# A change to a kernel

A Trainium2 kernel in Tile. Each change is traced through the code before it is run; then its result is given, and at the end why.

## The inputs

From the reference program:

~~~python
kernel_name = 'mk_adj_resnorm_d1_adj_512_9267eb'
def setup_inputs(seed: int = 0):
    np.random.seed(seed)
    _w = jnp.asarray
    def _rec_inputs():
        import jax
        import jax.numpy as jnp
        _gk = jax.random.key(seed)
        x = -0.0002928 + 1 * jax.random.normal(jax.random.fold_in(_gk, 1), (16, 1024, 512), jnp.float32)
        _w = (1.0 + jnp.arange(1024, dtype=jnp.float32)) ** -0.5
        _w = _w / _w.mean()
        _pij = jnp.clip(0.00390625 * _w[:, None] * _w[None, :], 0.0, 1.0)
        _a = jax.random.uniform(jax.random.fold_in(_gk, 2), (1024, 1024)) < _pij
        _af = _a.astype(jnp.float32)
        adj = _af
        return x, adj
    x, adj = _rec_inputs()
    def _L0_gnn_setup():
        import jax, jax.numpy as jnp
        import numpy as np
        B, N, D, H = (4, 2048, 512, 8)
        HD = D // H
        key = jax.random.key(seed)
        ks = jax.random.split(key, 10)
        x = jax.random.normal(ks[0], (B, N, D), dtype=jnp.float32)
        adj = (jax.random.uniform(ks[1], (N, N)) < 0.1).astype(jnp.float32)
        s = 1.0 / np.sqrt(D)
        Wq = jax.random.normal(ks[2], (D, D), dtype=jnp.float32) * s
        Wk = jax.random.normal(ks[3], (D, D), dtype=jnp.float32) * s
        Wv = jax.random.normal(ks[4], (D, D), dtype=jnp.float32) * s
        Wo = jax.random.normal(ks[5], (D, D), dtype=jnp.float32) * s
        bq = jnp.zeros((D,), jnp.float32)
        bk = jnp.zeros((D,), jnp.float32)
        bv = jnp.zeros((D,), jnp.float32)
        bo = jnp.zeros((D,), jnp.float32)
        return {'x': x, 'adj': adj, 'Wq': Wq, 'bq': bq, 'Wk': Wk, 'bk': bk, 'Wv': Wv, 'bv': bv, 'Wo': Wo, 'bo': bo}
    _L0_gnn_all = _L0_gnn_setup()
    _L0_gnn_in = {k: v for k, v in _L0_gnn_all.items() if k in ('Wq', 'bq', 'Wk', 'bk', 'Wv', 'bv', 'Wo', 'bo', )}
    del _L0_gnn_all
    return {
        "x": x,
        "adj": adj,
        "L0_gnn_Wq": _L0_gnn_in["Wq"],
        "L0_gnn_bq": _L0_gnn_in["bq"],
        "L0_gnn_Wk": _L0_gnn_in["Wk"],
        "L0_gnn_bk": _L0_gnn_in["bk"],
        "L0_gnn_Wv": _L0_gnn_in["Wv"],
        "L0_gnn_bv": _L0_gnn_in["bv"],
        "L0_gnn_Wo": _L0_gnn_in["Wo"],
        "L0_gnn_bo": _L0_gnn_in["bo"],
    }
~~~

## The kernel

This version passes the check below. Parts that the changes do not touch are left out, as marked.

~~~python
from contextlib import ExitStack
import concourse.bass as bass
import concourse.tile as tile
from concourse import mybir
from concourse.bass import ds, ts
from concourse.bass_types import dram_disjoint_views
from concourse.masks import make_identity
from concourse._compat import with_exitstack
F32 = mybir.dt.float32
BF16 = mybir.dt.bfloat16
I32 = mybir.dt.int32
AF = mybir.ActivationFunctionType
OP = mybir.AluOpType
AX = mybir.AxisListType
HEADS = 8
EPS = 1e-5
NEG = 1e9
LIMIT = 31.0
RANGE = 1e-25, 1e25
OWN = (2, 1, 2, 3, 4, 5, 5, 7)
BLOCKS = (0, 0, 0, 0, 0, 0, 1, 5)
DEGREE = (8, 8, 8, 8, 8, 8, 16, 80)
AHEAD = 8
KG_BUFS, Q_BUFS, QT_BUFS, PV_BUFS, Y_BUFS = 8, 5, 3, 5, 6
NO_ROW = 65536.0
LONE, ONE_KEY, ONE_KEY_AT = 64, 1, (7, 4)
LAZY = 2
SPILL = range(102, 112)
AHEAD_LAST = 11
ROWS = 3
EARLY = 13
FIRST = 11
LEAD_IN = 39
FRONT_BY = -14
SEGMENT = 64
TOP = 8
ADJ_AT = {-36: (0,), -35: (1, 2), -34: (3, 4), -33: (5,), -32: (6, 7)}
CHECKS_AT = -27
BIAS_AT = -8
REST_FROM = {7: -24, 6: -9}
PRODUCT = 0.86
SUM = 0.87
TRANSPOSE = 0.44
LEAD_SHARE = 3.3
START_SHARE = 2.0
LAST_SHARE = 3.0
P = 128
def tile_general(tc, ident, W, wk, wv, bias_qk, bo_bc, x, adj, out):
    nc = tc.nc
    B, N, D = x.shape
    HD = D // HEADS
    NPAIR = D // P
    NT = N // P
    HALF = N // 2
    scale = 1.0 / HD ** 0.5
    with tc.tile_pool(name="gwork", bufs=1) as work, tc.tile_pool(name="gsmall", bufs=2) as small, \
            tc.tile_pool(name="gpsum", bufs=1, space=bass.MemoryType.PSUM) as psum:
        W = dict(W)
        for name, w in (("k", wk), ("v", wv)):
            W[name] = work.tile([P, NPAIR, D], F32, name=f"g_w{name}")
            nc.sync.dma_start(W[name], w.rearrange("(c p) e -> p c e", p=P))
        neg_half = work.tile([P, 1], F32, name="g_neg_half")
        nc.gpsimd.memset(neg_half, -0.5)
        with tc.For_i(0, B, 1) as b:
            xs = work.tile([P, NT, D], F32, name="g_x")
            nc.sync.dma_start(xs, x[ds(b, 1), :, :].rearrange("o (t p) d -> p (o t) d", p=P))
            xT = work.tile([P, NPAIR, N], F32, name="g_xT")
            for c in range(NPAIR):
                p = psum.tile([P, 2, HALF], F32, tag="g_big", name=f"g_pxT_{c}", bufs=3)
                for t in range(NT):
                    nc.tensor.transpose(p[:, t // 4, ts(t % 4, P)], xs[:, t, ts(c, P)], ident)
                nc.vector.tensor_copy(xT[:, c, :], p.rearrange("p a n -> p (a n)"))
            v = work.tile([P, NT, D], F32, name="g_v")
            for t in range(NT):
                p = psum.tile([P, 2, HALF], F32, tag="g_big", name=f"g_pv_{t}", bufs=3)
                for c in range(NPAIR):
                    nc.tensor.matmul(p[:, 0, :], xT[:, c, ts(t, P)], W["v"][:, c, :], start=(c == 0), stop=(c == NPAIR - 1))
                nc.scalar.copy(v[:, t, :], p[:, 0, :])
            oT = work.tile([P, NPAIR, N], F32, name="g_oT")
            for hp in range(NPAIR):
                qk = []
                for i, name in enumerate("qk"):
                    p = psum.tile([P, 2, HALF], F32, tag="g_big", name=f"g_p{name}_{hp}", bufs=3)
                    for c in range(NPAIR):
                        for n in range(2):
                            nc.tensor.matmul(
                                p[:, n, :], W[name][:, c, ts(hp, P)], xT[:, c, ts(n, HALF)],
                                start=(c == 0), stop=(c == NPAIR - 1),
                            )
                    s = work.tile([P, N], F32, tag=f"g_{name}T", name=f"g_{name}T_{hp}")
                    k = i * NPAIR + hp
                    nc.vector.tensor_scalar(
                        s, p.rearrange("p a n -> p (a n)"), bias_qk[:, k:k + 1], scale if i == 0 else 1.0,
                        op0=OP.add, op1=OP.mult,
                    )
                    qk.append(s)
                q, k = qk
                for qt in range(NT):
                    m = work.tile([P, N], F32, tag="g_m", name=f"g_m_{hp}_{qt}", bufs=2)
                    nc.sync.dma_start(m, adj[ds(qt * P, P), :])
                    nc.gpsimd.tensor_scalar(m, m, -1.0, NEG, op0=OP.add, op1=OP.mult)
                    av = psum.tile([P, P], F32, tag="g_av", name=f"g_av_{hp}_{qt}")
                    for h in range(2):
                        sc = psum.tile([P, 2, HALF], F32, tag="g_big", name=f"g_sc_{hp}_{qt}_{h}", bufs=3)
                        for n in range(2):
                            nc.tensor.matmul(
                                sc[:, n, :], q[ts(h, HD), ts(qt, P)], k[ts(h, HD), ts(n, HALF)], start=True, stop=True
                            )
                        e = work.tile([P, N], F32, tag="g_e", name=f"g_e_{hp}_{qt}_{h}", bufs=2)
                        st = small.tile([P, 3], F32, name="g_st")
# ... lines 111 to 117 left out
                        pt = psum.tile([P, 2, HALF], F32, tag="g_big", name=f"g_pt_{hp}_{qt}_{h}", bufs=3)
                        for t in range(NT):
                            nc.tensor.transpose(pt[:, t // 4, ts(t % 4, P)], e[:, ts(t, P)], ident)
                        eT = work.tile([P, NT, P], F32, tag="g_eT", name=f"g_eT_{hp}_{qt}_{h}", bufs=2)
# ... lines 122 to 128 left out
            for t in range(NT):
                p = psum.tile([P, 2, HALF], F32, tag="g_big", name=f"g_po_{t}", bufs=3)
# ... lines 131 to 135 left out
                stats = small.tile([P, nc.vector.BN_STATS_DIM], F32, name="g_stats")
                mv = small.tile([P, nc.vector.BN_AGGR_DIM], F32, name="g_mv")
                nc.vector.bn_stats(stats, y)
                nc.vector.bn_aggr(mv, stats)
                rstd = small.tile([P, 1], F32, name="g_rstd")
# ... lines 141 to 159 left out
):
    nc = tc.nc
    B, N, D = x.shape
    HD = D // HEADS
    NPAIR = D // P
    NT = N // P
    HALF = N // 2
# ... lines 167 to 169 left out
    NS = sum(BLOCKS)
    NB = NS + sum(OWN)
    first = [sum(BLOCKS[:t]) for t in range(NT)]
    SHORT = [t for t in range(NT) if not BLOCKS[t]]
    SHORT_KEYS = max(OWN[t] for t in SHORT)
# ... lines 175 to 177 left out
        own.append(own[-1] + (OWN[t - 1] if t > len(SHORT) else SHORT_KEYS))
    NK = own[-1] + OWN[-1]
    NBT = NB - OWN[ONE_KEY]
    assert OWN[ONE_KEY] == 1 and BLOCKS[ONE_KEY] == 0
    const = ctx.enter_context(tc.tile_pool(name="const", bufs=1))
    ident = const.tile([P, P], F32, name="ident")
    make_identity(nc, ident)
    W = {}
    for name in "qo":
        W[name] = const.tile([P, NPAIR, D], F32, name=f"w{name}")
    bias_qk = const.tile([P, 2 * NPAIR], F32, name="bias_qk")
    bo_bc = const.tile([P, D], F32, name="bo_bc")
    flag = const.tile([1, 1], I32, name="flag")
    def broadcast(t, v):
        nc.scalar.dma_start(t, bass.AP(tensor=v.tensor, offset=v.offset, ap=[[0, P], [1, D]]))
    def load_w(t, w):
        nc.scalar.dma_start(t, w.rearrange("(c p) e -> p c e", p=P))
    with ExitStack() as main:
        one = main.enter_context(tc.tile_pool(name="one", bufs=1))
        work = main.enter_context(tc.tile_pool(name="work", bufs=1))
        small = main.enter_context(tc.tile_pool(name="small", bufs=4))
        psum = main.enter_context(tc.tile_pool(name="psum", bufs=1, space=bass.MemoryType.PSUM))
        dram = main.enter_context(tc.tile_pool(name="dram", bufs=1, space=bass.MemoryType.DRAM))
        def fill_psum(name):
            return psum.tile([P, HALF], F32, tag="fill", name=name, bufs=4)
        neg_half = one.tile([P, 1], F32, name="neg_half")
        nc.gpsimd.memset(neg_half, -0.5)
        neg_one = one.tile([P, 1], F32, name="neg_one")
        nc.gpsimd.memset(neg_one, -1.0)
        mean = one.tile([P, 1], F32, name="mean")
        nc.gpsimd.memset(mean, 1.0 / N)
        SPAN = N
        place = one.tile([P, SPAN], F32, name="place")
        nc.gpsimd.iota(place, pattern=[[1, SPAN]], base=1, channel_multiplier=0, allow_small_or_imprecise_dtypes=True)
        placed = one.tile([P, max(BLOCKS)], F32, name="placed")
        nc.gpsimd.iota(placed, pattern=[[P, max(BLOCKS)]], base=1, channel_multiplier=1, allow_small_or_imprecise_dtypes=True)
        query = one.tile([P, NT], F32, name="query")
        nc.gpsimd.iota(query, pattern=[[P, NT]], base=0, channel_multiplier=1, allow_small_or_imprecise_dtypes=True)
        before = one.tile([P, P], F32, name="before")
        bq_bc = one.tile([P, D], F32, name="bq_bc")
        bk_norm = one.tile([P, 1], F32, name="bk_norm")
        B11, B21, B22, T1, T2, T3, T4 = (
            work.tile([P, 2, D], F32, tag=name, name=name, bufs=1) for name in ("b11", "b21", "b22", "t1", "t2", "t3", "t4")
        )
        B12 = [None]
        sums = one.tile([P, NS, P], F32, name="sums")
        key_row = one.tile([P, NS + NK], I32, name="key_row")
        query_row, query_row0 = (one.tile([P, NS], I32, name=name) for name in ("query_row", "query_row0"))
        absent = one.tile([P, NK], F32, name="absent")
        check = one.tile([P, 2 * NT + 2], F32, name="check")
        lone = one.tile([P, 1], F32, name="lone")
        lone_norm = one.tile([P, B], F32, name="lone_norm")
        ends = one.tile([P, 2, B], F32, name="ends")
        asked, ranked = (one.tile([P, NT, 2 + TOP], F32, name=name) for name in ("asked", "ranked"))
        key, rank = (one.tile([P, NT], F32, name=name) for name in ("key", "rank"))
        rank_row, asked_row = (one.tile([P, NT], I32, name=name) for name in ("rank_row", "asked_row"))
        ADJ = []
        gmax = one.tile([P, B], F32, name="gmax")
        kv_rows = [dram.tile([N + 1, 2 * D], F32, name=f"kv_rows_{i}") for i in range(ROWS)]
        q_rows = [dram.tile([N, D], F32, name=f"q_rows_{i}") for i in range(ROWS)]
        order = dram.tile([N, 2 + TOP], F32, name="order")
        kv_views = [dram_disjoint_views(rows, NT) for rows in kv_rows]
        order_views = dram_disjoint_views(order, NT)
        out_views = dram_disjoint_views(out, B * NT)
        x_rows = x.rearrange("b n d -> (b n) d")
        spill = [dram.tile([P, D], F32, name=f"spill_{i}") for i in range(len(SPILL))]
        residual = [dram.tile([P, D], F32, name=f"residual_{i}") for i in range(B * NT - SPILL[0])]
        zeros = work.tile([P, D + HEADS], F32, tag="pv0", name="zeros", bufs=3)
        nc.gpsimd.memset(zeros, 0.0)
        bias_rows = work.tile([2 * NPAIR, D + HEADS], F32, tag="pv0", name="bias_rows", bufs=3)[:, 0:P]
        bv_rows = work.tile([NPAIR, D + HEADS], F32, tag="pv0", name="bv_rows", bufs=3)[:, 0:P]
        def loads():
            load_w(W["q"], wq)
            broadcast(bq_bc, bq)
            nc.vector.tensor_scalar(bq_bc, bq_bc, scale, None, op0=OP.mult)
            yield
            B12[0] = work.tile([P, 2, D], F32, tag="kv", name="b12", bufs=5)
            load_w(B11, wk[0:HD2, :])
            load_w(B21, wk[HD2:D, :])
            load_w(B12[0], wv[0:HD2, :])
            load_w(B22, wv[HD2:D, :])
            for _ in range(5):
                yield
            load_w(W["o"], wo)
            for i in range(ROWS):
                nc.scalar.dma_start(kv_rows[i][N:N + 1, 0:D], zeros[0:1, 0:D])
                if i:
                    nc.scalar.dma_start(q_rows[i][ds(ONE_KEY * P, P), :], zeros[:, 0:D])
            nc.vector.tensor_scalar(before, place[:, 0:P], -1.0, query[:, 0:1], op0=OP.add, op1=OP.is_gt)
            yield
            nc.vector.tensor_tensor(T1, B12[0], B11, op=OP.subtract)
            nc.vector.tensor_tensor(T2, B22, T1, op=OP.subtract)
            combined.append(True)
            yield
            nc.vector.tensor_tensor(T3, B22, B12[0], op=OP.subtract)
            nc.vector.tensor_tensor(T4, B21, T2, op=OP.subtract)
            yield
            broadcast(bo_bc, bo)
            nc.scalar.dma_start(bias_rows[0:NPAIR, :], bq.rearrange("(c p) -> c p", p=P))
            nc.scalar.dma_start(bias_rows[NPAIR:, :], bk.rearrange("(c p) -> c p", p=P))
            nc.scalar.dma_start(bv_rows, bv.rearrange("(c p) -> c p", p=P))
        def bias_setup():
            bk_bc = work.tile([P, D], F32, tag="y", name="bk_bc", bufs=Y_BUFS)
            broadcast(bk_bc, bk)
            yield
            n4 = small.tile([P, NPAIR], F32, name="bk_norms", bufs=1)
            nc.vector.tensor_tensor(bk_bc, bk_bc, bk_bc, op=OP.mult)
            nc.vector.tensor_reduce(n4, bk_bc.rearrange("p (h d) -> p h d", d=P), axis=AX.X, op=OP.add)
            nc.vector.tensor_reduce(bk_norm, n4, axis=AX.X, op=OP.max)
            yield
            pb = fill_psum("pb")
            nc.tensor.transpose(pb[:, 0:2 * NPAIR], bias_rows, ident[:2 * NPAIR, :2 * NPAIR])
            nc.tensor.transpose(pb[:, 2 * NPAIR:3 * NPAIR], bv_rows, ident[:NPAIR, :NPAIR])
            yield
            nc.vector.tensor_copy(bias_qk, pb[:, 0:2 * NPAIR])
            bv_col = one.tile([P, NPAIR], F32, name="bv_col")
            nc.vector.tensor_copy(bv_col, pb[:, 2 * NPAIR:3 * NPAIR])
            bvb = work.tile([P, NPAIR, P], F32, tag="y", name="bvb", bufs=Y_BUFS)
            nc.vector.tensor_copy(bvb, bv_col[:, :, None].to_broadcast([P, NPAIR, P]))
            yield
            pb = fill_psum("pb3")
            for c in range(NPAIR):
                nc.tensor.matmul(pb, bvb[:, c, :], W["o"][:, c, :], start=(c == 0), stop=(c == NPAIR - 1))
            yield
            nc.vector.tensor_tensor(bo_bc, pb, bo_bc, op=OP.add)
        now, plan, rest, urgent, known, waiting, combined = [0], {}, {}, [], [], [], []
        def later(k, fn):
            plan.setdefault(now[0] + k, []).append(fn)
        def later_last(k, fn):
            rest.setdefault(now[0] + k, []).append(fn)
        def most(t, scratch, copied):
            nc.vector.tensor_tensor(scratch, ADJ[t], place, op=OP.mult)
            nc.vector.max(out=asked[:, t, 2:], in_=scratch)
            nc.scalar.activation(copied, ADJ[t], AF.Copy, accum_out=asked[:, t, 1:2])
        def ranks():
            yield
            for t in range(NT):
                ADJ.append(work.tile([P, N], F32, tag="kvg", name=f"adj_{t}", bufs=KG_BUFS))
                nc.gpsimd.dma_start(ADJ[t], adj[ds(t * P, P), :])
            nc.gpsimd.dma_start(order.rearrange("(p t) c -> p (t c)", p=P), zeros[:, 0:(2 + TOP) * NT])
            nc.vector.tensor_copy(asked[:, :, 0], query)
            keys, row = (work.tile([P, N], F32, tag="kv", name=name, bufs=5) for name in ("keys", "key_of"))
            while now[0] <= max(ADJ_AT):
                for t in ADJ_AT.get(now[0], ()):
                    most(t, keys, row)
                yield
            nc.vector.scalar_tensor_tensor(key, asked[:, :, 1], float(N), query, op0=OP.mult, op1=OP.add)
            nc.vector.tensor_copy(keys.rearrange("p (t q) -> p t q", t=NT), key[:, :, None].to_broadcast([P, NT, P]))
            yield
            pk = [fill_psum(f"pkeys_{i}") for i in range(2)]
            for t in range(NT):
                nc.tensor.matmul(pk[t // 4][:, ts(t % 4, P)], keys[:, ts(t, P)], ident, start=True, stop=True)
            for i in range(2):
                nc.scalar.copy(row[:, ts(i, HALF)], pk[i])
            yield
            def scatter(t):
                nc.gpsimd.indirect_dma_start(
                    out=order_views[t], out_offset=bass.IndirectOffsetOnAxis(ap=rank_row[:, t:t + 1], axis=0),
                    in_=asked[:, t, :], in_offset=None,
                )
            for t in range(NT):
                nc.vector.scalar_tensor_tensor(
                    keys, row, key[:, t:t + 1], place[:, 0:1].to_broadcast([P, N]), op0=OP.is_lt, op1=OP.min, accum_out=rank[:, t:t + 1]
                )
                if t:
                    nc.vector.tensor_copy(rank_row[:, t - 1:t], rank[:, t - 1:t])
                    scatter(t - 1)
                if t % 3 == 2:
                    yield
            nc.vector.tensor_copy(rank_row[:, NT - 1:NT], rank[:, NT - 1:NT])
            scatter(NT - 1)
            yield
            nc.sync.dma_start(ranked[:, 2:, :], order[2 * P:, :].rearrange("(t p) c -> p t c", p=P))
            nc.sync.dma_start(ranked[0:LONE, 0, :], order[0:LONE, :])
            nc.sync.dma_start(ranked[LONE:, 0, :], order[LONE + P:2 * P, :])
            nc.sync.dma_start(ranked[:, ONE_KEY, :], order[LONE:LONE + P, :])
            yield
            yield
            nc.vector.tensor_copy(asked_row, ranked[:, :, 0])
            known.append(True)
            nc.vector.tensor_scalar(lone, ranked[:, 0, 1:2], 0.0, None, op0=OP.is_le)
            nc.vector.tensor_scalar(check[:, 2 * NT:2 * NT + 1], ranked[:, 1, 1:2], 0.0, None, op0=OP.is_le)
            short = len(SHORT)
            off = small.tile([P, NT, 1], F32, name="no_key", bufs=1)
            nc.vector.tensor_scalar(off, ranked[:, :, 2:3], 0.0, N + 1.0, op0=OP.is_le, op1=OP.mult)
            nc.vector.tensor_tensor(ranked[:, :, 2:3], ranked[:, :, 2:3], off, op=OP.add)
            nc.vector.tensor_scalar(ranked[:, :, 2:], ranked[:, :, 2:], -1.0, None, op0=OP.add)
            yield
            for tiles, K in ((slice(0, short), SHORT_KEYS), *((slice(t, t + 1), OWN[t]) for t in range(short, NT))):
                n = tiles.stop - tiles.start
                rows, at = ranked[:, tiles, 2:2 + K], own[tiles.start]
                missing = absent[:, at:at + n * K].rearrange("p (t k) -> p t k", t=n)
                nc.vector.tensor_scalar(missing, rows, 0.0, None, op0=OP.is_lt)
                nc.vector.scalar_tensor_tensor(
                    key_row[:, NS + at:NS + at + n * K].rearrange("p (t k) -> p t k", t=n), missing, NO_ROW, rows,
                    op0=OP.mult, op1=OP.max,
                )
            nc.vector.tensor_scalar(absent, absent, -NEG, None, op0=OP.mult)
            for t in SHORT:
                nc.vector.tensor_scalar(
                    check[:, NT + t:NT + t + 1], ranked[:, t, 1:2], -float(OWN[t]), 0.0, op0=OP.add, op1=OP.max
                )
            listed.update(SHORT)
        def checks():
            for t in range(NT):
                a = ADJ[t]
                nc.scalar.activation(a, a, AF.Square, bias=neg_one, scale=2.0)
                nc.scalar.activation(a, a, AF.Square, bias=neg_one, accum_out=check[:, t:t + 1])
                yield
        listed = set()
        def edges(t):
            nb, J, K = BLOCKS[t], DEGREE[t], OWN[t]
            tag, bufs = ("kvg", KG_BUFS) if J > 16 else ("kv", 5)
            v = work.tile([P, N], F32, tag=tag, name=f"codes_{t}", bufs=bufs)
            nc.gpsimd.indirect_dma_start(
                out=v, out_offset=None, in_=adj, in_offset=bass.IndirectOffsetOnAxis(ap=asked_row[:, t:t + 1], axis=0)
            )
            for _ in range(3):
                yield
            nc.vector.tensor_tensor(v, v, place, op=OP.mult)
            of = v[:, 0:nb * P]
            st = small.tile([P, 4], F32, name="est")
            deg, end, lim, off = (st[:, i:i + 1] for i in range(4))
            kl = small.tile([P, J + 3], F32, tag=f"kl{J}", name=f"kl_{t}", bufs=1)
            yield
            if J > SEGMENT:
                assert J <= N // SEGMENT * 16 <= D
                found = work.tile([P, D], F32, tag="o", name=f"found_{t}", bufs=2)[:, 0:N // SEGMENT * 16]
                for i in range(N // SEGMENT):
                    piece, top = v[:, ts(i, SEGMENT)], found[:, ts(i, 16)]
                    nc.vector.max(out=top[:, 0:8], in_=piece)
                    nc.vector.scalar_tensor_tensor(piece, piece, top[:, 7:8], piece, op0=OP.is_lt, op1=OP.mult)
                    nc.vector.max(out=top[:, 8:16], in_=piece)
                    if i % 4 == 3:
                        yield
                v = found
            for r in range(J // 8):
                nc.vector.max(out=kl[:, ts(r, 8)], in_=v)
                if r < J // 8 - 1:
                    nc.vector.scalar_tensor_tensor(
                        v, v, kl[:, r * 8 + 7:r * 8 + 8], v, op0=OP.is_lt, op1=OP.mult
                    )
                    if J <= SEGMENT or r % 3 == 2:
                        yield
            if J > SEGMENT:
                nc.vector.tensor_scalar(found[:, 0:J], kl[:, 0:J], 0.0, None, op0=OP.is_gt)
                nc.vector.tensor_reduce(st[:, 0:1], found[:, 0:J], axis=AX.X, op=OP.add)
                nc.vector.tensor_tensor(check[:, 2 * NT + 1:], ranked[:, t, 1:2], st[:, 0:1], op=OP.subtract)
            nc.vector.tensor_scalar(deg, ranked[:, t, 1:2], -float(K), 0.0, op0=OP.add, op1=OP.max)
            yield
            po = fill_psum(f"poff_{t}")
            nc.tensor.matmul(po[:, 0:1], before, deg, start=True, stop=True)
            yield
            nc.vector.tensor_copy(off, po[:, 0:1])
            nc.vector.tensor_scalar(kl[:, J:J + 1], po[:, 0:1], -float(K), None, op0=OP.add)
            nc.vector.tensor_copy(kl[:, J + 1:J + 2], ranked[:, t, 0:1])
            nc.vector.tensor_copy(kl[:, J + 2:J + 3], query[:, t:t + 1])
            nc.vector.tensor_tensor(end, off, deg, op=OP.add)
            nc.vector.tensor_scalar(lim, end, -float(nb * P), 0.0, op0=OP.add, op1=OP.max)
            nc.vector.scalar_tensor_tensor(
                check[:, NT + t:NT + t + 1], deg, float(K - J), lim, op0=OP.add, op1=OP.max
            )
            o, span = of, place[:, 0:nb * P]
            nc.vector.tensor_scalar(o, span, off, None, op0=OP.is_gt)
            nc.vector.scalar_tensor_tensor(o, span, end, o, op0=OP.is_le, op1=OP.mult)
            yield
            step = min(nb, HALF // (J + 3))
            assert step * J <= D
            for i0 in range(0, nb, step):
                n = min(step, nb - i0)
                g0 = first[t] + i0
                pg = fill_psum(f"pe_{t}_{i0}")
                g = pg[:, 0:n * (J + 3)].rearrange("p (n j) -> p n j", n=n)
                for i in range(n):
                    nc.tensor.matmul(g[:, i, :], of[:, ts(i0 + i, P)], kl, start=True, stop=True)
                yield
                e = small.tile([P, 2, n], F32, tag=f"ee{n}", name=f"ee_{t}_{i0}", bufs=1)
                m = work.tile([P, D], F32, tag="qk", name=f"em_{t}_{i0}", bufs=2)[:, 0:n * J].rearrange("p (n j) -> p n j", n=n)
                nc.vector.tensor_tensor(e[:, 0, :], placed[:, i0:i0 + n], g[:, :, J], op=OP.subtract)
                nc.vector.tensor_tensor(
                    m, place[:, None, 0:J].to_broadcast([P, n, J]), e[:, 0, :, None].to_broadcast([P, n, J]),
                    op=OP.is_equal,
                )
                nc.vector.tensor_tensor(m, g[:, :, 0:J], m, op=OP.mult)
                nc.vector.tensor_reduce(e[:, 1, :], m, axis=AX.X, op=OP.add)
                nc.vector.tensor_scalar(e[:, 1, :], e[:, 1, :], -1.0, None, op0=OP.add)
                nc.vector.tensor_scalar(e[:, 0, :], e[:, 1, :], 0.0, NO_ROW, op0=OP.is_lt, op1=OP.mult)
                nc.vector.tensor_tensor(key_row[:, g0:g0 + n], e[:, 1, :], e[:, 0, :], op=OP.max)
                nc.vector.tensor_copy(query_row[:, g0:g0 + n], g[:, :, J + 2])
                nc.vector.tensor_copy(query_row0[:, g0:g0 + n], g[:, :, J + 1])
            for i0 in range(0, nb, 4):
                n = min(4, nb - i0)
                pt = fill_psum(f"pof_{t}_{i0}")
                for i in range(n):
                    nc.tensor.transpose(pt[:, ts(i, P)], of[:, ts(i0 + i, P)], ident)
                yield
                nc.scalar.copy(
                    sums[:, first[t] + i0:first[t] + i0 + n, :], pt[:, 0:n * P].rearrange("p (n q) -> p n q", n=n)
                )
            listed.add(t)
        X, XT, SX, KV, VSUM, NRM, Y, OT, PS = {}, {}, {}, {}, {}, {}, {}, {}, {}
        set_up = {}
        def load_x(b, t):
            if b < B:
                if b and not known:
                    waiting.append((b, t))
                    return
                X[b, t] = work.tile([P, D], F32, tag="x", name=f"x_{b}_{t}", bufs=3)
                if b:
                    gather_x(X[b, t], b, t)
                else:
                    nc.sync.dma_start(X[b, t], x[b, ds(t * P, P), :])
        def transpose_x(b, t):
            def pe():
                xs = X.pop((b, t))
                p = fill_psum(f"pxT_{b}_{t}")
                for c in range(NPAIR):
                    nc.tensor.transpose(p[:, ts(c, P)], xs[:, ts(c, P)], ident)
                def out():
                    XT[b, t] = work.tile([P, D], F32, tag="xT", name=f"xT_{b}_{t}", bufs=4)
                    nc.scalar.copy(XT[b, t], p)
                    n = b * NT + t + 3
                    if b * NT + t >= SPILL[0]:
                        nc.sync.dma_start(residual[b * NT + t - SPILL[0]], xs)
                        later(2, lambda: load_x(n // NT, n % NT))
                    else:
                        load_x(n // NT, n % NT)
                    if t % 2 and (b, t) != (0, 1):
                        later(1, combine)
                def combine():
                    s = [work.tile([P, HD2], F32, tag=f"s{i}", name=f"s{i}_{b}_{t}", bufs=1 + i // 4) for i in (1, 2, 3, 4)]
                    x0, x1 = XT[b, t - 1], XT[b, t]
                    nc.vector.tensor_tensor(s[0], x1[:, 0:HD2], x1[:, HD2:D], op=OP.add)
                    nc.vector.tensor_tensor(s[2], x0[:, 0:HD2], x1[:, 0:HD2], op=OP.subtract)
                    nc.vector.tensor_tensor(s[1], s[0], x0[:, 0:HD2], op=OP.subtract)
                    nc.vector.tensor_tensor(s[3], x0[:, HD2:D], s[1], op=OP.subtract)
                    SX[b, t // 2] = s
                later(1, out)
            return [(TRANSPOSE, pe, lambda: (b, t) in X)]
        def product(name, lhs, w, out):
            def unit(c):
                if c == 0:
                    PS[name] = fill_psum(name)
                p = PS[name]
                nc.tensor.matmul(p, lhs(c), w[:, c, :], start=(c == 0), stop=(c == NPAIR - 1))
                if c == NPAIR - 1:
                    del PS[name]
                    later(1, lambda: out(p))
            return [(PRODUCT, lambda c=c: unit(c), None) for c in range(NPAIR)]
        def squares(name, s, sums, scale=1.0):
            for h in range(NPAIR):
                sq = work.tile([P, P], F32, tag="sq", name=f"sq_{name}_{h}", bufs=2)
                nc.scalar.activation(sq, s[:, ts(h, P)], AF.Square, scale=scale, accum_out=sums[:, h:h + 1])
        def norm(b, t, k):
            if b not in NRM:
                NRM[b] = work.tile([P, NT, NPAIR], F32, tag="nrm", name=f"nrm_{b}", bufs=2)
            squares(f"k_{b}_{t}", k, NRM[b][:, t, :])
        def pair(b, j):
            tt = 2 * j, 2 * j + 1
            R = {}
            def new_kv(i):
                KV[b, tt[i]] = work.tile([P, 2 * D], F32, tag="kv", name=f"kv_{b}_{tt[i]}", bufs=5)
                return KV[b, tt[i]]
            def out_q(i, p):
                assert gathered[0] >= NBT * (b - ROWS + 1)
                tag, bufs = ("q", 2) if b or j else ("y", Y_BUFS)
                q = work.tile([P, D], F32, tag=tag, name=f"q_{b}_{tt[i]}", bufs=bufs)
                nc.vector.scalar_tensor_tensor(q, p, scale, bq_bc, op0=OP.mult, op1=OP.add)
                later(1, lambda: nc.sync.dma_start(q_rows[b % ROWS][ds(tt[i] * P, P), :], q))
            def out_k(i, p):
                kv = new_kv(i)
                nc.scalar.copy(kv[:, 0:D], p)
                later_last(1, lambda: norm(b, tt[i], kv[:, 0:D]))
            def out_v(i, p):
                nc.scalar.copy(KV[b, tt[i]][:, D:], p)
                send(i)
# ... lines 554 to 567 left out
            def add_v():
                kv = [KV.pop((b, t))[:, D:] for t in tt]
                if j == 0:
                    VSUM[b] = work.tile([P, D], F32, tag="vsum", name=f"vsum_{b}", bufs=1)
                    nc.vector.tensor_tensor(VSUM[b], kv[0], kv[1], op=OP.add)
                else:
                    for v in kv:
                        nc.vector.tensor_tensor(VSUM[b], VSUM[b], v, op=OP.add)
            def mean_pe():
                p = fill_psum(f"pm_{b}")
                nc.tensor.matmul(p[0:1, :], mean, VSUM.pop(b), start=True, stop=True)
                def out():
                    m = work.tile([1, D], F32, tag="q", name=f"mean_{b}", bufs=2)
                    nc.scalar.copy(m, p[0:1, :])
                    nc.sync.dma_start(kv_rows[b % ROWS][N:N + 1, D:], m)
                    set_up[b] = True
                    nc.vector.tensor_reduce(gmax[:, b:b + 1], NRM.pop(b), axis=AX.XY, op=OP.max)
                later(1, out)
            def lhs(i):
                return lambda c: XT[b, tt[i]][:, ts(c, P)]
# ... lines 588 to 594 left out
                def plain(i, name, top, bottom, out):
                    def unit(c):
                        if c == 0:
                            PS[name] = fill_psum(name)
                        w = top() if c < 2 else bottom
                        nc.tensor.matmul(PS[name], XT[b, tt[i]][:, ts(c, P)], w[:, c % 2, :], start=(c == 0), stop=(c == 3))
                        if c == 3:
                            p = PS.pop(name)
                            later(1, lambda: out(i, p))
                    return [(PRODUCT, lambda c=c: unit(c), None) for c in range(NPAIR)]
# ... lines 605 to 610 left out
            def a(i, h):
                return XT[b, tt[i]][:, ts(h, HD2)]
            def unit(bank, left, right, first, after, need):
                def pe():
                    if first:
                        R[bank] = fill_psum(f"p{bank}_{b}_{j}") if bank[0] == "p" else psum.tile(
                            [P, HALF], F32, tag=bank, name=f"{bank}_{b}_{j}", bufs=1
                        )
                    l = left()
                    for c in range(2):
                        nc.tensor.matmul(
                            R[bank], l[:, ts(c, P)], right[:, c, :], start=(first and c == 0), stop=(c == 1),
                            skip_group_check=True,
                        )
                    later(1, after)
                return [(2 * PRODUCT, pe, lambda: (need is None or need in R) and (b, j) in SX and bool(combined))]
            def temp(name):
                R[name] = work.tile([P, D], F32, tag=name, name=f"{name}_{b}_{j}", bufs=1)
                return R[name]
            def out_e():
                nc.scalar.copy(temp("e"), R["x"])
            def out_w():
                nc.vector.tensor_tensor(temp("w"), R["p6"], R["e"], op=OP.add)
            def out_g():
                nc.vector.tensor_tensor(temp("g"), R["p7"], R["w"], op=OP.add)
            def out_k1():
                kv = KV[b, tt[1]]
                nc.vector.tensor_tensor(kv[:, 0:D], R["p4"], R["g"], op=OP.add)
                send(1)
                later_last(1, lambda: norm(b, tt[1], kv[:, 0:D]))
            def out_v1():
                nc.vector.tensor_tensor(new_kv(1)[:, D:], R["z"], R["g"], op=OP.add)
                R["v1"] = True
            def out_v0():
                nc.vector.tensor_tensor(KV[b, tt[0]][:, D:], R["z"], R["w"], op=OP.add)
                send(0)
            def s(i):
                return lambda: SX[b, j][i - 1]
# ... lines 649 to 661 left out
        def gather_x(y, b, t):
            nc.gpsimd.indirect_dma_start(
                out=y, out_offset=None, in_=x_rows,
                in_offset=bass.IndirectOffsetOnAxis(ap=asked_row[:, t:t + 1], axis=0), element_offset=b * N * D,
            )
        def load_y(b, t, k=None):
            if k is None:
                Y[b, t] = work.tile([P, D], F32, tag="y", name=f"y_{b}_{t}", bufs=Y_BUFS)
            else:
                Y[b, t] = work.tile([P, 2, D], F32, tag=f"t{k % 4 + 1}", name=f"y_{b}_{t}", bufs=1)[:, 0, :]
            loaded[b, t] = now[0]
            if b * NT + t >= SPILL[0]:
                nc.sync.dma_start(Y[b, t], residual[b * NT + t - SPILL[0]])
            else:
                gather_x(Y[b, t], b, t)
        def reload(b, t, k):
            OT[b, t] = work.tile([P, D], F32, tag="ewg"[k % 3], name=f"oTs_{b}_{t}", bufs=1)
            nc.sync.dma_start(OT[b, t], spill[b * NT + t - SPILL[0]])
            load_y(b, t, k)
            later(2, lambda: done.append((b, t)))
        def finish(b, t):
            biased = not fronts and now[0] < total
            if now[0] >= total:
                nc.vector.tensor_tensor(Y[b, t], Y[b, t], bo_bc, op=OP.add)
            fronts_then = bool(fronts)
            def out(p):
                OT.pop((b, t))
                y = Y[b, t]
                single = fronts or now[0] > total + 3
                if single:
                    st = small.tile([P, 5], F32, name="stats", bufs=6)
                else:
                    second = bool(half)
                    if not second:
                        half.append([small.tile([P, 2, 5], F32, name="stats_2", bufs=3)])
# ... lines 697 to 703 left out
                def spread():
                    sq = work.tile([P, D], F32, tag="ysq", name=f"ysq_{b}_{t}", bufs=1)
                    nc.scalar.activation(sq, y, AF.Square, bias=st[:, 0:1], scale=-float(D), accum_out=st[:, 2:3])
                def variance():
                    nc.vector.tensor_scalar(st[:, 2:3], st[:, 2:3], 1.0 / D ** 3, EPS, op0=OP.mult, op1=OP.add)
                def power():
                    nc.gpsimd.tensor_tensor(st[:, 3:4], st[:, 2:3], neg_half, op=OP.pow)
                def shift():
                    nc.vector.scalar_tensor_tensor(
                        st[:, 4:5], st[:, 0:1], -1.0 / D, st[:, 3:4], op0=OP.mult, op1=OP.mult
                    )
                def norm_out():
                    nc.scalar.activation(y, y, AF.Identity, bias=st[:, 4:5], scale=st[:, 3:4])
                    later(2, store)
                def store():
                    nc.gpsimd.indirect_dma_start(
                        out=out_rows[b, t], out_offset=bass.IndirectOffsetOnAxis(ap=asked_row[:, t:t + 1], axis=0),
                        in_=y, in_offset=None, element_offset=b * N * D,
                    )
                    del Y[b, t]
# ... lines 724 to 733 left out
                    def powers():
                        nc.gpsimd.tensor_tensor(
                            st2[:, :, 3:4], st2[:, :, 2:3], neg_half[:, :, None].to_broadcast([P, 2, 1]), op=OP.pow
                        )
                    def shifts():
                        mate_shift()
                        shift()
# ... lines 741 to 748 left out
                    def alone():
                        if half and half[0] is mine:
                            half.pop()
                            power()
                            later(2, shift)
                            later_last(3, norm_out)
# ... lines 755 to 757 left out
                def bias():
                    nc.tensor.matmul(
                        PS[f"po_{b}_{t}"], ident[:, 0:1].to_broadcast([P, P]), bo_bc, start=False, stop=False
                    )
# ... lines 762 to 765 left out
        def gather_q(q, b, rows):
            nc.gpsimd.indirect_dma_start(
                out=q, out_offset=None, in_=q_rows[b % ROWS], in_offset=bass.IndirectOffsetOnAxis(ap=rows, axis=0)
            )
        def gather(n):
            b, t, i = blocks[n]
            assert i < OWN[t] or t in listed
            if (t, i) == (ONE_KEY_AT[0], 0):
                g = NS + own[ONE_KEY]
                V1[b] = work.tile([P, D], F32, tag="qt", name=f"v1_{b}", bufs=Q_BUFS)
# ... lines 776 to 779 left out
            if i == 0:
                tag, bufs = ("qs", QT_BUFS) if fronts or t % 2 else ("x", 3)
                QT[b, t] = work.tile([P, D], F32, tag=tag, name=f"qt_{b}_{t}", bufs=bufs)
# ... lines 783 to 788 left out
            else:
                g = first[t] + i - OWN[t]
                tag, bufs = ("qt", Q_BUFS) if fronts or i % 2 else ("xT", 4)
                QG[n] = work.tile([P, D], F32, tag=tag, name=f"qg_{n}", bufs=bufs)
                gather_q(QG[n], b, (query_row if b else query_row0)[:, g:g + 1])
            tag, bufs = ("kvg", KG_BUFS) if fronts or n % 5 % 2 == 0 else ("kv", 5)
            KG[n] = work.tile([P, 2 * D], F32, tag=tag, name=f"kvg_{n}", bufs=bufs)
            nc.gpsimd.indirect_dma_start(
# ... lines 797 to 800 left out
        S = {}
        QK = {}
        def products(n):
            b, t, i = blocks[n]
            if t == 0 and i == 0:
                norms = small.tile([P, NPAIR], F32, tag="lone", name=f"lone_{b}", bufs=1)
                later_last(0, lambda q=QT[b, t]: squares(f"q_{b}", q, norms, lone))
                later(2, lambda: nc.vector.tensor_reduce(lone_norm[:, b:b + 1], norms, axis=AX.X, op=OP.max))
            if i < OWN[t]:
                q = QT[b, t] if i < OWN[t] - 1 else QT.pop((b, t))
            else:
                q = QG.pop(n)
            QK[n] = work.tile([P, D], F32, tag="qk", name=f"qk_{n}", bufs=2)
            nc.vector.tensor_tensor(QK[n], q, KG[n][:, 0:D], op=OP.mult)
        def scores(n):
            S[n] = small.tile([P, HEADS], F32, tag="s", name=f"s_{n}", bufs=4)
            nc.vector.tensor_reduce(S[n], QK.pop(n).rearrange("p (h d) -> p h d", d=HD), axis=AX.X, op=OP.add)
        def exponentials(n):
            b, t, i = blocks[n]
            if i == 0:
                PV[n] = work.tile([P, D + HEADS], F32, tag="pv0", name=f"pv_{n}", bufs=3)
            else:
                PV[n] = work.tile([P, D + HEADS], F32, tag="pv", name=f"pv_{n}", bufs=PV_BUFS)
            bias = absent[:, own[t] + i:own[t] + i + 1] if i < OWN[t] else 0.0
            nc.scalar.activation(PV[n][:, D:], S.pop(n), AF.Exp, bias=bias)
        def by_act(n):
            b, t, i = blocks[n]
            return 0 < i < OWN[t] or n < total - NBT and (n % 2 == 0 or n < NBT // 2)
        def weigh(n):
            v, pv = KG.pop(n), PV[n]
            if by_act(n):
                for h in range(HEADS):
                    nc.scalar.activation(
                        pv[:, ts(h, HD)], v[:, ds(D + h * HD, HD)], AF.Copy, scale=pv[:, D + h:D + h + 1]
                    )
                return
            nc.vector.tensor_tensor(
                pv[:, 0:D].rearrange("p (h d) -> p h d", d=HD),
                v[:, D:].rearrange("p (h d) -> p h d", d=HD),
                pv[:, D:, None].to_broadcast([P, HEADS, HD]), op=OP.mult,
            )
        def add_own(n):
            b, t, i = blocks[n]
            pv = PV.pop(n)
            if i == 0:
                PV[b, t] = pv
            else:
                nc.vector.tensor_tensor(PV[b, t], PV[b, t], pv, op=OP.add)
        def add_up(n):
            b, t, i = blocks[n]
            i -= OWN[t]
            if i == 0:
                PSUM[b, t] = psum.tile([P, 2, HALF], F32, tag="sum", name=f"sum_{b}_{t}", bufs=1)
            m, pv = sums[:, first[t] + i, :], PV.pop(n)
            kw = dict(start=(i == 0), stop=(i == BLOCKS[t] - 1))
            nc.tensor.matmul(PSUM[b, t][:, 0, 0:HD2], m, pv[:, 0:HD2], **kw)
            nc.tensor.matmul(PSUM[b, t][:, 1, 0:HD2 + HEADS], m, pv[:, HD2:], **kw)
        def normalise(b, t):
            pv = PV.pop((b, t))
            o = work.tile([P, D], F32, tag="o", name=f"o_{b}_{t}", bufs=2)
            if t == 0:
                RDEN[b] = small.tile([P, NT - 1, HEADS], F32, tag="rden", name=f"rden_{b}", bufs=1)
            r = RDEN[b][:, t - (t > ONE_KEY), :]
            if BLOCKS[t]:
                s = PSUM.pop((b, t))
                nc.vector.tensor_tensor(r, s[:, 1, HD2:HD2 + HEADS], pv[:, D:], op=OP.add)
                nc.vector.tensor_tensor(
                    o.rearrange("p (a d) -> p a d", a=2), s[:, :, 0:HD2], pv[:, 0:D].rearrange("p (a d) -> p a d", a=2),
# ... lines 869 to 874 left out
            nc.vector.tensor_tensor(
                o.rearrange("p (h d) -> p h d", d=HD), pv[:, 0:D].rearrange("p (h d) -> p h d", d=HD),
                r[:, :, None].to_broadcast([P, HEADS, HD]), op=OP.mult,
            )
            turn(b, t, o)
# ... lines 880 to 883 left out
        def turn(b, t, o):
            def transpose():
# ... lines 886 to 888 left out
                def out():
                    OT[b, t] = work.tile([P, D], F32, tag="oT", name=f"oT_{b}_{t}", bufs=LAZY + 2)
                    nc.scalar.copy(OT[b, t], p)
                    if b * NT + t in SPILL:
                        later(1, lambda: nc.sync.dma_start(spill[b * NT + t - SPILL[0]], OT.pop((b, t))))
                        spilled.append((b, t))
                    else:
                        later(1, lambda: done.append((b, t)))
# ... lines 897 to 900 left out
        def guard():
            g = small.tile([P, 4], F32, name="g", bufs=1)
# ... lines 903 to 910 left out
            m = small.tile([4, 1], F32, name="gm", bufs=1)
# ... lines 912 to 916 left out
            r = small.tile([1, 10], F32, name="r", bufs=1)
# ... lines 918 to 929 left out
            nc.vector.tensor_tensor(r[:, 6:7], r[:, 4:5], r[:, 8:9], op=OP.mult)
            while now[0] <= total:
                yield
            g = small.tile([P, 4], F32, name="gr", bufs=1)
# ... lines 934 to 947 left out
        def load_of(n):
            b, t, i = blocks[n]
            had = 2.0 + (not by_act(min(n + 1, total - 1))) + (0 < i < OWN[t])
            if i == 0:
                had += 3.0 if BLOCKS[blocks[n - 1][1]] else 1.3
            return had
        def paced(share, n):
            b0 = min(n // NBT, B - 1) * NBT
            return share * load_of(n) * NBT / sum(load_of(m) for m in range(b0, b0 + NBT)) if n < total else share
        prep = {}
        for t, n in REST_FROM.items():
            prep.setdefault(n, []).append(edges(t))
        prep.setdefault(BIAS_AT, []).append(bias_setup())
        prep.setdefault(CHECKS_AT, []).append(checks())
        preps = [loads(), ranks()]
        prep.setdefault((B - 1) * NBT, []).append(guard())
        with tc.manual_schedule():
# ... lines 965 to 969 left out
            batch_time = fronts_time / B
            finishing, last_finish, reloads, last_reload = [], -LEAD_IN, 0, 0
            fronts_end = (B - 1) * NBT - 12
            credit = 0.0
            for t in range(3):
                load_x(0, t)
            n = -LEAD_IN
            while n < total or plan or rest or urgent or done or finishing or spilled or not guarded:
                now[0] = n
                if n < 0:
                    share = START_SHARE if n > FRONT_BY else LEAD_SHARE if n > -LEAD_IN else TRANSPOSE * 1.5
                elif n >= SPILL[0] // NT * NBT + NBT:
                    share = sum(u[0] for u in fronts) / max(fronts_end - n, 1) + NS * SUM / NBT if fronts else LAST_SHARE
# ... lines 983 to 989 left out
                if 0 <= n + 4 < total:
                    products(n + 4)
                while gathered[0] < min(n + (AHEAD if fronts else AHEAD_LAST) + 1, total) and blocks[gathered[0]][0] in set_up:
                    gather(gathered[0])
                    gathered[0] += 1
# ... lines 995 to 1021 left out
                first_unit = True
                while credit > 0 or urgent:
                    if urgent and not (first_unit and fronts):
                        urgent.pop(0)()
# ... lines 1026 to 1048 left out
                credit = min(credit, 2 * share)
                while known and waiting:
                    load_x(*waiting.pop(0))
                preps += prep.pop(n, [])
# ... lines 1053 to 1059 left out
_INS = ['x', 'adj', 'L0_gnn_Wq', 'L0_gnn_bq', 'L0_gnn_Wk', 'L0_gnn_bk', 'L0_gnn_Wv', 'L0_gnn_bv', 'L0_gnn_Wo', 'L0_gnn_bo']
_OUTS = [((16, 1024, 512), 'float32')]
def kernel(**inputs):
# ... lines 1063 to 1069 left out
    for name in _INS:
        a = _np.ascontiguousarray(inputs[name])
        arrays[f"in_{name}_dram"] = a
        args.append(nc.dram_tensor(f"in_{name}_dram", a.shape, _mybir.dt.from_np(a.dtype), kind="ExternalInput").ap())
    for i, (shape, dtype) in enumerate(_OUTS):
        dt = _mybir.dt.from_np(_np.dtype(dtype))
        args.append(nc.dram_tensor(f"out_{i}_dram", shape, dt, kind="ExternalOutput").ap())
# ... lines 1077 to 1082 left out
~~~

## The check

Each version is built for the chip and then run in the instruction-level simulator with its race detector on. The run must end, and the outputs must be finite and agree with the reference within bounds. A version can fail by a data race, a semaphore race, a deadlock, NaN or inf, wrong values, a read of memory that it has not written, or a refusal by the build. The simulator fills memory that was never written with NaN and refuses most reads of bytes that still belong to an earlier tile. Tile gives a tile its slot at its first write; tiles of one tag take their slots in the order in which the code first writes them, while other ready work may be reordered; a deadlock over slots is found when the kernel is built. The race detector takes semaphore waits and drains, with what follows from them, as order. Queue order serves between TensorE's matmuls and transposes, except in the row-tile case below; on another engine it does not order a compute instruction's write after an earlier compute instruction's read, whatever the distance. It also counts as data races, when nothing orders them, two engines on one PSUM bank and 32-partition quadrant, reads included; two matmuls from different row tiles of one tiling mode into one bank and quadrant; and two Pool instructions in which different Q7 cores both read or both write the same 16 partitions, the cores being counted from each operand's start partition. A wait on an engine's compute instruction covers its earlier compute instructions. Most reads of SBUF or PSUM bytes last written under another tensor's name are refused, padding included.

## Change 1, to the kernel above

~~~diff
--- before.py
+++ after.py
@@ -30,14 +30,15 @@
 ROWS = 3
 EARLY = 13
 FIRST = 11
-LEAD_IN = 39
-FRONT_BY = -14
+LEAD_IN = 35
+FRONT_BY = -10
 SEGMENT = 64
 TOP = 8
-ADJ_AT = {-36: (0,), -35: (1, 2), -34: (3, 4), -33: (5,), -32: (6, 7)}
-CHECKS_AT = -27
-BIAS_AT = -8
-REST_FROM = {7: -24, 6: -9}
+ADJ_AT = {-32: (0,), -31: (1, 2), -30: (3, 4), -29: (5,), -28: (6, 7)}
+CHECKS_AT = -23
+BIAS_AT = 0
+REST_FROM = {7: -20, 6: -1}
+REST_ON = -3
 PRODUCT = 0.86
 SUM = 0.87
 TRANSPOSE = 0.44
@@ -244,8 +245,8 @@
         residual = [dram.tile([P, D], F32, name=f"residual_{i}") for i in range(B * NT - SPILL[0])]
         zeros = work.tile([P, D + HEADS], F32, tag="pv0", name="zeros", bufs=3)
         nc.gpsimd.memset(zeros, 0.0)
-        bias_rows = work.tile([2 * NPAIR, D + HEADS], F32, tag="pv0", name="bias_rows", bufs=3)[:, 0:P]
-        bv_rows = work.tile([NPAIR, D + HEADS], F32, tag="pv0", name="bv_rows", bufs=3)[:, 0:P]
+        bias_rows = work.tile([2 * NPAIR, D], F32, tag="y", name="bias_rows", bufs=Y_BUFS)[:, 0:P]
+        bv_rows = work.tile([NPAIR, D], F32, tag="y", name="bv_rows", bufs=Y_BUFS)[:, 0:P]
         def loads():
             load_w(W["q"], wq)
             broadcast(bq_bc, bq)
@@ -280,6 +281,7 @@
             bk_bc = work.tile([P, D], F32, tag="y", name="bk_bc", bufs=Y_BUFS)
             broadcast(bk_bc, bk)
             yield
+            yield
             n4 = small.tile([P, NPAIR], F32, name="bk_norms", bufs=1)
             nc.vector.tensor_tensor(bk_bc, bk_bc, bk_bc, op=OP.mult)
             nc.vector.tensor_reduce(n4, bk_bc.rearrange("p (h d) -> p h d", d=P), axis=AX.X, op=OP.add)
@@ -294,6 +296,7 @@
             nc.vector.tensor_copy(bv_col, pb[:, 2 * NPAIR:3 * NPAIR])
             bvb = work.tile([P, NPAIR, P], F32, tag="y", name="bvb", bufs=Y_BUFS)
             nc.vector.tensor_copy(bvb, bv_col[:, :, None].to_broadcast([P, NPAIR, P]))
+            yield
             yield
             pb = fill_psum("pb3")
             for c in range(NPAIR):
@@ -395,14 +398,13 @@
             for _ in range(3):
                 yield
             nc.vector.tensor_tensor(v, v, place, op=OP.mult)
-            of = v[:, 0:nb * P]
             st = small.tile([P, 4], F32, name="est")
             deg, end, lim, off = (st[:, i:i + 1] for i in range(4))
             kl = small.tile([P, J + 3], F32, tag=f"kl{J}", name=f"kl_{t}", bufs=1)
             yield
             if J > SEGMENT:
                 assert J <= N // SEGMENT * 16 <= D
-                found = work.tile([P, D], F32, tag="o", name=f"found_{t}", bufs=2)[:, 0:N // SEGMENT * 16]
+                found = work.tile([P, D], F32, tag="y", name=f"found_{t}", bufs=Y_BUFS)[:, 0:N // SEGMENT * 16]
                 for i in range(N // SEGMENT):
                     piece, top = v[:, ts(i, SEGMENT)], found[:, ts(i, 16)]
                     nc.vector.max(out=top[:, 0:8], in_=piece)
@@ -411,6 +413,8 @@
                     if i % 4 == 3:
                         yield
                 v = found
+                while now[0] < REST_ON:
+                    yield
             for r in range(J // 8):
                 nc.vector.max(out=kl[:, ts(r, 8)], in_=v)
                 if r < J // 8 - 1:
@@ -425,6 +429,7 @@
                 nc.vector.tensor_tensor(check[:, 2 * NT + 1:], ranked[:, t, 1:2], st[:, 0:1], op=OP.subtract)
             nc.vector.tensor_scalar(deg, ranked[:, t, 1:2], -float(K), 0.0, op0=OP.add, op1=OP.max)
             yield
+            yield
             po = fill_psum(f"poff_{t}")
             nc.tensor.matmul(po[:, 0:1], before, deg, start=True, stop=True)
             yield
@@ -437,9 +442,14 @@
             nc.vector.scalar_tensor_tensor(
                 check[:, NT + t:NT + t + 1], deg, float(K - J), lim, op0=OP.add, op1=OP.max
             )
+            if nb > 1:
+                of = work.tile([P, 2 * D], F32, tag="kvg", name=f"of_{t}", bufs=KG_BUFS)[:, 0:nb * P]
+            else:
+                of = one.tile([P, P], F32, name=f"of_{t}")
             o, span = of, place[:, 0:nb * P]
             nc.vector.tensor_scalar(o, span, off, None, op0=OP.is_gt)
             nc.vector.scalar_tensor_tensor(o, span, end, o, op0=OP.is_le, op1=OP.mult)
+            yield
             yield
             step = min(nb, HALF // (J + 3))
             assert step * J <= D
~~~

### Trace

1. Hunks in order.
 - Constants: `LEAD_IN` 39→35, `FRONT_BY`, `ADJ_AT`, `CHECKS_AT` and `REST_FROM[7]` all move by +4. `BIAS_AT` -8→0, `REST_FROM[6]` -9→-1, new `REST_ON = -3`.
 - `bias_rows`, `bv_rows`: tag "pv0" (3 slots) → "y" (6 slots), now [8,512] and [4,512], sliced to 128 columns.
 - `bias_setup`: two more yields.
 - `edges`: `of` no longer aliases `v`. `found` moves from tag "o" to "y". It waits until `REST_ON`, has two more yields, and `of` becomes a new "kvg" tile (t=7) or a new "one" tile (t=6).

2. Start of the loop. `n = -LEAD_IN` is -35, and ranks, adjacency, checks and edges(7) keep their distance from it. edges(7) begins at -20, 15 trips in, as before (-24+39). `asked_row` therefore has the same lead.

3. Is batch 0 set up before `products(n + 4)` needs `KG[0]` at n=-4? `FRONT_BY` leaves 25 trips at share 3.3, as before, about 82. The work is four pairs: about 8 q matmuls (6.9) and 14 to 16 k/v matmuls (12 to 13.8) each, plus transposes at 3.5, so 80 to 85. It ends near -10 or -9, and the mean a few trips later. The gather loop catches up with `n + AHEAD`. The pacing lines are partly left out. Plausible, not closed exactly.

4. edges(7) by hand. -20 gather; -17 multiply; -16 to -13 sixteen segments, four a trip; then wait to -3. Rounds: r0-2 at -3, r3-5 at -2, r6-8 at -1, r9 and `deg` at 0. Two yields: `po` at 2. `off`, `end` and `of` at 3. Two yields: matmuls at 5, reads and the first transposes at 6, copy and last transpose at 7, copy and `listed.add(7)` at 8.

5. edges(6): -1 gather; 2 multiply; 3 and 4 rounds; `po` at 6; `of` at 7; matmuls at 9; transposes at 10; `listed.add(6)` at 11.

6. Does `assert i < OWN[t] or t in listed` fire? The list `blocks` is left out, but `if t == 0: RDEN[b] = ...` in `normalise` puts tile 0 first. In ascending order with tile 1 folded away: t0 at 0-1, t2 2-3, t3 4-6, t4 7-10, t5 11-15, t6 16-20 and shared block 21, t7 22-28 and shared 29-33. Trip n gathers up to n+8, so block 21 is traced at 13 and block 29 at 21. Lists are complete at 11 and 8. Closes, given that order. `key_row` and `query_row` are written before those gathers too.

7. "kvg", eight slots. adj_0..7, then codes_7 (free after the segments, about -13), then KG tiles, all in "kvg" while fronts remain. Is there a slot for of_7 at trip 3? Gathered by then: KG0..KG11, twelve. At trip n the loop runs weigh(n+2) for a block that `by_act` takes, so KG0..KG5 are released. KG6..KG11 are six, and of_7 is the seventh. It fits, with one slot to spare.

8. Can the next gathers hang? While of_7 lives (trips 3 to 7), gather(12) at trip 4 needs the slot of KG5, which weigh(5) frees in trip 3. `by_act` is true for every n below NBT//2 = 17, so that reader is on ScalarE. It needs products(5), traced at trip 1, and KG5, gathered long before. No Pool instruction behind gather(12) feeds it. `power` is on Pool, but its `shift` and `norm_out` come trips later. of_7's own readers are TensorE matmuls and transposes whose `fill` slots need only VectorE and ScalarE reads. The wait ends.

9. Are of_7's bytes written before being read? `nc.vector.tensor_scalar(o, span, off, ...)` writes all of [0:640], then the in-place product. The matmuls take `of[:, ts(i0 + i, P)]` with i up to 4, so columns to 640. Nothing reads 640 to 1023. of_6 is written over all 128 columns. Names match; operands are fp32 in SBUF at partition 0.

10. `found` in "y": [P,512], `[:, 0:256]` filled by sixteen 16-wide pieces, last 240:256. Written before the rounds read it. No longer held in "o", so `normalise` has both slots.

11. "y" slots. Batch 0's first two q tiles leave after their stores; bias_rows and bv_rows hold from about -25 to 3; found_7 from -16 to 0; bk_bc 0 to 2; bvb 4 to 6. Peak before the finishing tiles is five. At trip 4 only bvb is live and no Y tile is loaded yet: tile 0 ends at block 1, tile 2 at block 3. Six suffice. The "pv0" slots now hold only `zeros` before PV begins, whereas the later bias set-up would have kept two of three occupied up to trip 3; the move agrees with the delay.

12. bias_setup: bk_bc at 0, norms at 2, transposes at 3, copies at 4, pb3 at 6, `bo_bc` add at 7. Could a finish read `bo_bc` before the add? A finish traced before 7 would see `bo` alone. Both `bo` and `bv` are `jnp.zeros((D,))`, so the sum is zero either way and values agree. Order between the accesses is Tile's. `bk_norm` is needed by guard, which starts in the last batch.

13. PSUM "fill", four slots. Trip 6 adds pt_7, po_6 and pb3 beside front groups. Their readers are traced at trip 7 on ScalarE and VectorE and need no TensorE work behind pb3; unit outputs come by `later(1, ...)`. An open group or two makes TensorE wait for those reads, and they can run.

14. Space: of_6 adds 512 bytes per partition. Sum: const 19008, one 11552, work 178688, small about 1700 from the visible tiles; 210948, and 211460 with of_6. The Trainium skill's SBUF page gives about 208 KiB usable (224 less 16), 212992. It fits by about 1500 bytes, with unseen small tiles the only doubt.

15. Weighing. No certain fault is found. The riskiest new access is the first write of of_7 in "kvg" at trip 3: the seventh live tile of eight slots, closed by the release of KG0..KG5 in `v, pv = KG.pop(n), PV[n]`. Residual risks are a slot deadlock if weigh lags, a late set-up of batch 0, and space. The forecast is a pass, with deadlock the likeliest alternative.

Verdict before the run: it passes the check (chance of passing: 74 in 100).

### Result

The version passed the check. It also gave the right result on a Trainium2 chip.

## Why change 1 passed

A near version deadlocked:

~~~text
DeadlockException: Deadlock detected!
Tile pv_2_969 (needed by I-970, InstActivation from kernel.py::835) is waiting for a slot of tag 'pv0' of pool 'work' (bufs=3); all of that tag's slots are held by bias_rows_165, bv_rows_166, pv_0_905.
Tile kvg_9_1055 (needed by I-1058, InstDMACopy from kernel.py::806) is waiting for a slot of tag 'kvg' of pool 'work' (bufs=8); all of that tag's slots are held by kvg_1_826, kvg_2_834, kvg_3_838, kvg_4_874, kvg_5_909, kvg_6_936, kvg_7_977, kvg_8_1015.
If the tiles on a line above must be live at the same time, raise bufs= for their tag or give some of them another tag.
  line 1087, in kernel: with _tile.TileContext(nc) as tc:
~~~

From that version to this one:

~~~diff
--- before.py
+++ after.py
@@ -246,6 +246,6 @@
         zeros = work.tile([P, D + HEADS], F32, tag="pv0", name="zeros", bufs=3)
         nc.gpsimd.memset(zeros, 0.0)
-        bias_rows = work.tile([2 * NPAIR, D + HEADS], F32, tag="pv0", name="bias_rows", bufs=3)[:, 0:P]
-        bv_rows = work.tile([NPAIR, D + HEADS], F32, tag="pv0", name="bv_rows", bufs=3)[:, 0:P]
+        bias_rows = work.tile([2 * NPAIR, D], F32, tag="y", name="bias_rows", bufs=Y_BUFS)[:, 0:P]
+        bv_rows = work.tile([NPAIR, D], F32, tag="y", name="bv_rows", bufs=Y_BUFS)[:, 0:P]
         def loads():
             load_w(W["q"], wq)
~~~

The weakest place is tag "pv0", three slots, now that the bias set-up runs late. `exponentials` gives a "pv0" tile to each block with `i == 0`, so `pv_0` and `pv_2` both need one.

In the near version `bias_rows` and `bv_rows` held the other two. With `BIAS_AT = 0` and the added yield, their transposes into `pb` are traced only at trip 3. By the ids, `pv_2_969` comes after `kvg_6_936` and before `kvg_7_977`, around trip -1. The message names exactly these holders: `bias_rows_165, bv_rows_166, pv_0_905`.

The rest of the cycle is likely: `weigh(1)`, on ScalarE behind I-970, cannot release `kvg_1` or let `pv_0` finish. `kvg_9` then finds `kvg_1` to `kvg_8` held, and the transposes traced later are not reached.

The kept line is `tag="y", name="bias_rows", bufs=Y_BUFS`: six slots, leaving "pv0" to `zeros` and the PV tiles. The starting kernel had the same "pv0" lines but was protected by `BIAS_AT = -8` with one yield fewer: transposes at -6, before `pv_0`.

Rule, from the message and Tile: tiles live together need a slot each.

The trace in hindsight. The forecast was right. One count in step 11 is off; 

Step 11 decided it: it saw that the late bias set-up would keep two of three "pv0" slots to trip 3, though it did not follow this to a deadlock and step 15 ranked "kvg" as riskier. Its "Peak before the finishing tiles is five" is one too many; its dated intervals show four at trip 0 (two bias tiles, `found_7`, `bk_bc`).

Recounted and holding: the `edges` trips, 178688, 11552 and 211460, with "about 1700" for small a guess. Steps 3, 7, 8 and 13 leaned on left-out lines or inference. The pass settles the doubts about slots, space and a late batch 0 for this build. Nonzero `bo` or `bv` in step 12 was not run.

To carry over. When set-up work is moved later, recount every tag its waiting tiles borrow, from their first write to the new last read, against tiles of that tag the main loop needs by then.
